# A change to a kernel

A Trainium2 kernel in Tile for eight cores. Each change is traced through the code before it is run; then its result is given, and at the end why.

## The inputs

From the reference program:

~~~python
kernel_name = 'mk_sandwich_d1_jaxref_r8_681cf9'
_drawn_inputs = setup_float32
def setup_float32(seed: int=0):
    np.random.seed(seed)
    _w = jnp.asarray
    def _L0_attn_setup():
        import jax, jax.numpy as jnp
        import numpy as np
        H = 16
        NB = 64
        NH = 6
        key = jax.random.key(0)
        k = jax.random.split(key, 6)
        E = 128
        B, S = (2, 256)
        return {'x': jax.random.normal(k[0], (B, S, E), jnp.float32), 'Wq': jax.random.normal(k[1], (E, E), jnp.float32) * E ** (-0.5), 'bq': jax.random.normal(k[2], (E,), jnp.float32) * 0.02, 'Wv': jax.random.normal(k[3], (E, E), jnp.float32) * E ** (-0.5), 'bv': jax.random.normal(k[4], (E,), jnp.float32) * 0.02, 'hyperplanes': jax.random.normal(k[5], (E // H + 1, NH), jnp.float32)}
    _L0_attn_in = _L0_attn_setup()
    def _L0_ffn_setup():
        import jax, jax.numpy as jnp
        import numpy as np
        D_IN, D_HID = (128, 512)
        def _ternary(key, shape):
            return jax.random.randint(key, shape, -1, 2).astype(jnp.float32)
        def _tlin(x, w, s):
            return jnp.einsum('bsi,oi->bso', x, w) * s
        key = jax.random.key(0)
        ks = jax.random.split(key, 12)
        inv = lambda fan: 1.0 / np.sqrt(fan).astype(np.float32)
        return {'x': jax.random.normal(ks[0], (4, 256, D_IN), dtype=jnp.float32), 'w1_w': _ternary(ks[1], (D_HID, D_IN)), 'w1_s': jax.random.uniform(ks[2], (D_HID,), dtype=jnp.float32) * inv(D_IN), 'w2_w': _ternary(ks[3], (D_HID, D_IN)), 'w2_s': jax.random.uniform(ks[4], (D_HID,), dtype=jnp.float32) * inv(D_IN), 'h1_w': _ternary(ks[5], (D_HID, D_HID)), 'h1_s': jax.random.uniform(ks[6], (D_HID,), dtype=jnp.float32) * inv(D_HID), 'h2_w': _ternary(ks[7], (D_HID, D_HID)), 'h2_s': jax.random.uniform(ks[8], (D_HID,), dtype=jnp.float32) * inv(D_HID), 'w3_w': _ternary(ks[9], (D_IN, D_HID)), 'w3_s': jax.random.uniform(ks[10], (D_IN,), dtype=jnp.float32) * inv(D_HID)}
    _L0_ffn_in = _L0_ffn_setup()
    _d = {'L0_attn_x': _L0_attn_in['x'], 'L0_attn_Wq': _L0_attn_in['Wq'], 'L0_attn_bq': _L0_attn_in['bq'], 'L0_attn_Wv': _L0_attn_in['Wv'], 'L0_attn_bv': _L0_attn_in['bv'], 'L0_attn_hyperplanes': _L0_attn_in['hyperplanes'], 'L0_ffn_w1_w': _L0_ffn_in['w1_w'], 'L0_ffn_w1_s': _L0_ffn_in['w1_s'], 'L0_ffn_w2_w': _L0_ffn_in['w2_w'], 'L0_ffn_w2_s': _L0_ffn_in['w2_s'], 'L0_ffn_h1_w': _L0_ffn_in['h1_w'], 'L0_ffn_h1_s': _L0_ffn_in['h1_s'], 'L0_ffn_h2_w': _L0_ffn_in['h2_w'], 'L0_ffn_h2_s': _L0_ffn_in['h2_s'], 'L0_ffn_w3_w': _L0_ffn_in['w3_w'], 'L0_ffn_w3_s': _L0_ffn_in['w3_s']}
    _x0 = _d['L0_attn_x']
    _d['L0_attn_x'] = jax.random.normal(jax.random.fold_in(jax.random.key(0), 1), (16, 512, 128), dtype=_x0.dtype)
    del _x0
    return _d
def setup_float32(seed=0):
    import zlib
    import numpy as np
    out = dict(_drawn_inputs(seed))
    spreads = {}
    factors = {'L0_attn_bv': 3.199}
    for name, (base, spread) in spreads.items():
        noise = np.random.default_rng([zlib.crc32(name.encode()), seed]).standard_normal(out[name].shape)
        drawn = base * np.exp(spread * noise) if base else spread * noise
        out[name] = jnp.asarray(drawn.astype(out[name].dtype))
    for name, factor in factors.items():
        out[name] = (out[name] * factor).astype(out[name].dtype)
    return out
def setup_inputs():
    return {k: jnp.asarray(v).astype(jnp.bfloat16) for k, v in setup_float32(0).items()}
~~~

## The kernel

This version passes the check below. Lines that stand in the diff are not repeated here, as marked.

~~~python
import math
from concourse import mybir
import concourse.bass as bass
ALU = mybir.AluOpType
AF = mybir.ActivationFunctionType
AX = mybir.AxisListType
BF = mybir.dt.bfloat16
F32 = mybir.dt.float32
NB_ = 2
NT = 4
NH = 16
EPS = 1e-5
BETA = math.sqrt(62.0 / math.sqrt(128.0))
def input_shard_spec():
    return {"L0_attn_x": (("core_a", "core_b", "hbm"), None, None)}
def kernel(tc, ins, outs):
    nc = tc.nc
    x_in = ins["L0_attn_x"]
    out = outs[0]
    from contextlib import ExitStack
    with ExitStack() as st:
        cp = st.enter_context(tc.sbuf_pool(name="const", bufs=1))
# ... lines 23 to 32 stand in the diff
        nc.sync.dma_start(out=x_sb[:, 0], in_=x_in[0, :, :].rearrange("(p i) e -> p i e", i=NT))
        nc.scalar.dma_start(out=wqv[:, 0], in_=ins["L0_attn_Wq"][:, :])
        nc.sync.dma_start(out=wqv[:, 1], in_=ins["L0_attn_Wv"][:, :])
        hyp = cp.tile([9, 6], BF, name="hyp")
        bqc = cp.tile([128, 1], BF, name="bqc")
        bvB = cp.tile([128, 128], BF, name="bvB")
        nc.scalar.dma_start(out=hyp[:], in_=ins["L0_attn_hyperplanes"][:, :])
        nc.sync.dma_start(out=bqc[:], in_=ins["L0_attn_bq"][:].unsqueeze(1))
# ... lines 41 to 47 stand in the diff
        idg = ident[:].rearrange("p (g r d) -> p g r d", g=4, r=4)
        ones = cp.tile([128, 128], BF, name="ones")
        nc.vector.memset(ones[:], 1.0)
        cst = cp.tile([128, 8], F32, name="cst")
        for col, val in ((0, EPS), (1, math.log(BETA)), (2, 0.0), (3, -0.5)):
            nc.vector.memset(cst[:, col:col + 1], val)
        cmat = cp.tile([128, 128], BF, name="cmat")
        nc.vector.tensor_scalar(cmat[:], ident[:], -1.0 / 128.0, None, ALU.add)
        SelL = cp.tile([128, 2, 4, 4, 32], BF, name="SelL")
        SelR = cp.tile([128, 2, 4, 4, 32], BF, name="SelR")
        selm = cp.tile([16, 4, 4, 32], BF, name="selm")
        w6 = cp.tile([128, 6], BF, name="w6")
        Vp = cp.tile([128, NB_ * NT, NH, 32], BF, name="Vp")
        bm = cp.tile([128, 16], BF, name="bm")
        HB = cp.tile([128, 16, 6], BF, name="HB")
        pw = cp.tile([96, 16], BF, name="pw")
        thr = cp.tile([96, 1], F32, name="thr")
        bq = cp.tile([128, 1], F32, name="bq")
        id62 = cp.tile([128, 128], BF, name="id62")
        lones = cp.tile([128, 1], F32, name="lones")
# ... lines 68 to 75 stand in the diff
                nc.tensor.transpose(tp[:, 128 * j:128 * j + 128], wqv[:, j], ident[:])
            wT = wp.tile([128, 256], BF, name="wT", bufs=1)
            nc.scalar.copy(wT[:], tp[:, 0:256])
            ps = psS()
            nc.tensor.matmul(ps[:, 0:256], lhsT=cmat[:], rhs=wT[:], start=True, stop=True)
# ... lines 81 to 109 stand in the diff
                             start=True, stop=True, skip_group_check=True)
            nc.vector.tensor_tensor(HB[:], bm[:].unsqueeze(2).to_broadcast([128, 16, 6]),
# ... lines 112 to 125 stand in the diff
            nc.gpsimd.tensor_tensor(sb4, sb4, id4[:, :, 0:8].unsqueeze(1).to_broadcast([128, 4, 4, 8]), ALU.add)
            nc.gpsimd.tensor_copy(selbv[:, :, :, 8], id4[:, :, 8].unsqueeze(1).to_broadcast([128, 4, 4]))
            nc.gpsimd.memset(Vp[:, NT:], 0.0)
            nc.gpsimd.memset(Vp[:, NT:, :, 8:9], 1.0)
        def layernorm_stats(src, nt, name, bias_col, use_pool=False):
            mv = wp.tile([128, nt, 2], F32, name=name + "mv")
            for i in range(nt):
                stt = wp.tile([128, 6], F32, name=name + "st", bufs=4)
                nc.vector.bn_stats(stt[:], src(i))
                nc.vector.bn_aggr(mv[:, i], stt[:])
            rs = wp.tile([128, nt], F32, name=name + "rs")
            if use_pool:
                ve = wp.tile([128, nt], F32, name=name + "ve")
                nc.gpsimd.tensor_scalar(ve[:], mv[:, :, 1], EPS, None, ALU.add)
                nc.gpsimd.tensor_tensor(rs[:], ve[:], cst[:, 3:4].to_broadcast([128, nt]), ALU.pow)
            else:
                ln = wp.tile([128, nt], F32, name=name + "ln")
# ... lines 143 to 153 stand in the diff
            if eng == 0:
                nc.scalar.activation(L[:], ps[:], AF.Identity, bias=lones[:])
# ... lines 156 to 164 stand in the diff
            R = cp.tile([128, 512], BF, name="R_%d_%d" % (b, g))
            if eng == 0:
                nc.scalar.copy(R[:], ps[:])
            else:
                nc.vector.tensor_copy(R[:], ps[:])
            S["R"][g] = R
# ... lines 171 to 180 stand in the diff
            rsh = wp.tile([128, NT], BF, name="rsh")
# ... lines 182 to 262 stand in the diff
            rsv = wp.tile([128, NT], F32, name="rsv")
# ... lines 264 to 275 stand in the diff
                nc.tensor.matmul(mp[0:16, 128 * i:128 * i + 128], lhsT=mn[:, i], rhs=ident[:], start=(i == 0), stop=(i == 3), skip_group_check=True)
            mrow = wp.tile([16, 512], BF, name="mrow")
# ... lines 278 to 346 stand in the diff
            t = wp.tile([128, NT, 128], F32, name="lt")
            for i in range(NT):
                nc.vector.tensor_scalar(t[:, i], O[:, NT * b + i], mv[:, i, 0:1], rs[:, i:i + 1], ALU.subtract, ALU.mult)
            nc.gpsimd.tensor_tensor(x1[:, NT * b:NT * b + NT], t[:], x_sb[:, b], ALU.add)
            mv, rs = layernorm_stats(lambda i: x1[:, NT * b + i], NT, "l3", 2)
# ... lines 352 to 358 stand in the diff
        w1T = cp.tile([128, 4, 128], BF, name="w1T")
        w2T = cp.tile([128, 4, 128], BF, name="w2T")
        h1T = cp.tile([128, 4, 512], BF, name="h1T")
        h2T = cp.tile([128, 4, 512], BF, name="h2T")
# ... lines 363 to 369 stand in the diff
            nc.scalar.copy(w1T[:].rearrange("p m o -> p (m o)"), tp[:, 0:512])
            nc.scalar.copy(w2T[:].rearrange("p m o -> p (m o)"), tp[:, 512:1024])
# ... lines 372 to 386 stand in the diff
        gT = cp.tile([128, 4, NB_, 512], BF, name="ff", bufs=2)
        h1o = cp.tile([128, 4, NB_, 512], BF, name="ff", bufs=2)
        h2o = cp.tile([128, 4, NB_, 512], BF, name="ff", bufs=2)
# ... lines 390 to 409 stand in the diff
                for k in range(4):
                    nc.tensor.matmul(ps[:, 128 * i:128 * i + 128], lhsT=h2o[:, k, b, 128 * i:128 * i + 128], rhs=w3T[:, k],
                                     start=(i == 0 and k == 0), stop=(i == 3 and k == 3), skip_group_check=True)
            mv, rs = layernorm_stats(lambda i: ps[:, 128 * i:128 * i + 128], NT, "l4", 2, use_pool=True)
            t = wp.tile([128, NT, 128], F32, name="lt4")
            for i in range(NT):
                nc.vector.tensor_scalar(t[:, i], ps[:, 128 * i:128 * i + 128], mv[:, i, 0:1], rs[:, i:i + 1], ALU.subtract, ALU.mult)
            nc.vector.tensor_tensor(yo[:, NT * b:NT * b + NT], t[:], x1[:, NT * b:NT * b + NT], ALU.add)
        def drain(gen):
            for _ in gen:
                pass
        sc_b = cp.tile([128, 17], BF, name="sc_b")
        sc = cp.tile([128, 17], F32, name="sc")
        w1n = cp.tile([128, 4, 128], BF, name="w1n")
        w2n = cp.tile([128, 4, 128], BF, name="w2n")
        h1n = cp.tile([128, 4, 512], BF, name="h1n")
        h2n = cp.tile([128, 4, 512], BF, name="h2n")
        w3n = cp.tile([128, 512], BF, name="w3n")
        def load_weights():
            nc.sync.dma_start(out=w1n[:], in_=ins["L0_ffn_w1_w"][:, :].rearrange("(m p) i -> p m i", p=128))
            nc.sync.dma_start(out=w2n[:], in_=ins["L0_ffn_w2_w"][:, :].rearrange("(m p) i -> p m i", p=128))
            nc.sync.dma_start(out=h1n[:], in_=ins["L0_ffn_h1_w"][:, :].rearrange("(m p) i -> p m i", p=128))
            nc.sync.dma_start(out=h2n[:], in_=ins["L0_ffn_h2_w"][:, :].rearrange("(m p) i -> p m i", p=128))
            nc.sync.dma_start(out=w3n[:], in_=ins["L0_ffn_w3_w"][:, :])
            for k, n in enumerate(("w1_s", "w2_s", "h1_s", "h2_s")):
# ... lines 435 to 469 stand in the diff
            ffn_h(gT, h1T, h1o, 8, b)
        for b in range(NB_):
            ffn_h(h1o, h2T, h2o, 12, b)
            ffn_out(b)
        every = cp.tile([128, 8, NB_ * NT * 128], BF, name="big", bufs=2)
        with tc.collective(replica_groups=[list(range(8))], shared_outs=[every[:]], sems=1) as cc:
            (recv,) = cc.sems
            inc = cc.remote_dma_broadcast_einops(every[:], yo[:].rearrange("p t e -> p (t e)"), remote_sem=recv, repeat="R p f -> S p R f")
            cc.wait_inc(recv, 16, acquire=[every[:]])
        ov = out[:, :, :].rearrange("(r b) (p i) e -> p r b i e", b=NB_, i=NT)
        ev = every[:].rearrange("p r (b i e) -> p r b i e", b=NB_, i=NT)
        for r in range(8):
            eng = nc.sync if r % 2 == 0 else nc.scalar
            eng.dma_start(out=ov[:, r].rearrange("p b i e -> p b (i e)"), in_=ev[:, r].rearrange("p b i e -> p b (i e)"))
~~~

## The check

Each version is built for the chip and then run in the instruction-level simulator with its race detector on. The run must end, and the outputs must be finite and agree with the reference within bounds. A version can fail by a data race, a semaphore race, a deadlock, NaN or inf, wrong values, a read of memory that it has not written, or a refusal by the build. The simulator fills memory that was never written with NaN and refuses most reads of bytes that still belong to an earlier tile. Tile gives a tile its slot at its first write; tiles of one tag take their slots in the order in which the code first writes them, while other ready work may be reordered; a deadlock over slots is found when the kernel is built.

## Change 1, to the kernel above

~~~diff
--- before.py
+++ after.py
@@ -23,10 +23,10 @@
         wp = st.enter_context(tc.sbuf_pool(name="work", bufs=2))
         pp = st.enter_context(tc.psum_pool(name="ps", bufs=1))
         dp = st.enter_context(tc.tile_pool(name="dram", bufs=1, space=bass.MemoryType.DRAM))
-        def psA():
-            return pp.tile([128, 2, 512], F32, name="a", bufs=2)
         def psS(dt=F32):
-            return pp.tile([128, 512 if dt == F32 else 1024], dt, name="s", bufs=4)
+            return pp.tile([128, 512 if dt == F32 else 1024], dt, name="s", bufs=7)
+        def psM(dt=F32):
+            return pp.tile([128, 512 if dt == F32 else 1024], dt, name="m", bufs=1)
         nc.scalar.preload_act_table_set("natural_log_exp_and_others")
         x_sb = cp.tile([128, NB_, NT, 128], BF, name="x_sb")
         wqv = cp.tile([128, 2, 128], BF, name="wqv")
@@ -41,7 +41,7 @@
         nc.sync.dma_start(out=x_sb[:, 1], in_=x_in[1, :, :].rearrange("(p i) e -> p i e", i=NT))
         nc.sync.dma_start(out=bvB[:], in_=ins["L0_attn_bv"][:].partition_broadcast(128))
         ident = cp.tile([128, 128], BF, name="ident")
-        nc.vector.memset(ident[:], 0.0)
+        nc.gpsimd.memset(ident[:], 0.0)
         nc.gpsimd.affine_select(out=ident[:], in_=ident[:], compare_op=ALU.not_equal, fill=1.0, base=0,
                                 pattern=[[-1, 128]], channel_multiplier=1)
         id4 = ident[:].rearrange("p (r k) -> p r k", r=4)
@@ -68,8 +68,35 @@
         selbv = cp.tile([128, 4, 4, 9], BF, name="selbv")
         wh = cp.tile([128, 256], BF, name="wh")
         wl = cp.tile([128, 128], BF, name="wl")
+        rep8 = cp.tile([8, 16, 8], BF, name="rep8")
+        hrep = cp.tile([9, 16, 6], BF, name="hrep")
         O = cp.tile([128, NB_ * NT, 128], F32, name="O")
         x1 = cp.tile([128, NB_ * NT, 128], F32, name="x1")
+        def consts_0():
+            for n in range(6):
+                nc.gpsimd.memset(w6[:, n:n + 1], float(2 ** n))
+            nc.vector.memset(SelL[:], 0.0)
+            nc.vector.memset(SelR[:], 0.0)
+            nc.vector.memset(Vp[:, 0:NT], 0.0)
+            nc.vector.memset(Vp[:, 0:NT, :, 8:9], 1.0)
+            nc.gpsimd.memset(selm[:], 0.0)
+            nc.vector.tensor_scalar(cmat[:], ident[:], -1.0 / 128.0, None, ALU.add)
+            with nc.allow_low_precision(reason="one nonzero term"):
+                nc.vector.tensor_reduce(out=bm[:], in_=ident[:].rearrange("p (h d) -> p h d", d=8), axis=AX.X, op=ALU.add)
+            for c in (0, 1):
+                nc.gpsimd.tensor_copy(SelL[:, 0, :, :, 8 * c:8 * c + 8], idg)
+            nc.gpsimd.tensor_copy(SelL[:, 1, :, :, 16:24], idg)
+            pwt = cp.tile([96, 16, 6], BF, name="pwt")
+            nc.gpsimd.tensor_tensor(pwt[:], ident[0:96, 0:96].rearrange("p (h n) -> p h n", n=6),
+                                    w6[0:96].unsqueeze(1).to_broadcast([96, 16, 6]), ALU.mult)
+            nc.vector.tensor_reduce(out=lones[:], in_=id4[:, :, 24:25], axis=AX.XY, op=ALU.add)
+            nc.vector.tensor_copy(rep8[:], ident[0:8, 0:8].unsqueeze(1).to_broadcast([8, 16, 8]))
+            for c in (0, 2):
+                nc.gpsimd.tensor_copy(SelR[:, 0, :, :, 8 * c:8 * c + 8], idg)
+            nc.gpsimd.tensor_copy(SelR[:, 1, :, :, 8:16], idg)
+            nc.gpsimd.tensor_copy(selm[:, :, :, 24], ident[0:16, 0:16].rearrange("p (g r) -> p g r", g=4))
+            with nc.allow_low_precision(reason="one nonzero term"):
+                nc.vector.tensor_reduce(out=pw[:], in_=pwt[:], axis=AX.X, op=ALU.add)
         def consts_w():
             tp = psS(BF)
             for j in range(2):
@@ -81,29 +108,9 @@
             nc.scalar.copy(wh[:], ps[:, 0:256])
             nc.vector.tensor_tensor(wl[:], ps[:, 0:128], wh[:, 0:128], ALU.subtract)
         def consts_a():
-            with nc.allow_low_precision(reason="one nonzero term"):
-                nc.vector.tensor_reduce(out=bm[:], in_=ident[:].rearrange("p (h d) -> p h d", d=8), axis=AX.X, op=ALU.add)
-            for n in range(6):
-                nc.gpsimd.memset(w6[:, n:n + 1], float(2 ** n))
-            pwt = cp.tile([96, 16, 6], BF, name="pwt")
-            nc.gpsimd.tensor_tensor(pwt[:], ident[0:96, 0:96].rearrange("p (h n) -> p h n", n=6),
-                                    w6[0:96].unsqueeze(1).to_broadcast([96, 16, 6]), ALU.mult)
-            with nc.allow_low_precision(reason="one nonzero term"):
-                nc.vector.tensor_reduce(out=pw[:], in_=pwt[:], axis=AX.X, op=ALU.add)
             nc.vector.tensor_scalar(bq[:], bqc[:], BETA, None, ALU.mult)
-            nc.gpsimd.memset(SelL[:], 0.0)
-            for c in (0, 1):
-                nc.gpsimd.tensor_copy(SelL[:, 0, :, :, 8 * c:8 * c + 8], idg)
-            nc.gpsimd.tensor_copy(SelL[:, 1, :, :, 16:24], idg)
-            nc.vector.tensor_copy(lones[:], ones[:, 0:1])
-            nc.vector.tensor_reduce(out=lones[:], in_=id4[:, :, 24:25], axis=AX.XY, op=ALU.add)
-            nc.gpsimd.memset(Vp[:, 0:NT], 0.0)
-            nc.gpsimd.memset(Vp[:, 0:NT, :, 8:9], 1.0)
+            nc.vector.tensor_copy(hrep[:], hyp[:].unsqueeze(1).to_broadcast([9, 16, 6]))
             ps = psS()
-            rep8 = cp.tile([8, 16, 8], BF, name="rep8")
-            hrep = cp.tile([9, 16, 6], BF, name="hrep")
-            nc.vector.tensor_copy(rep8[:], ident[0:8, 0:8].unsqueeze(1).to_broadcast([8, 16, 8]))
-            nc.vector.tensor_copy(hrep[:], hyp[:].unsqueeze(1).to_broadcast([9, 16, 6]))
             nc.tensor.matmul(ps[:, 0:6], lhsT=rep8[:].rearrange("p h d -> p (h d)"), rhs=hyp[0:8, :],
                              start=True, stop=True, skip_group_check=True)
             nc.tensor.matmul(ps[0:96, 6:7], lhsT=hrep[:].rearrange("p h n -> p (h n)"), rhs=ident[0:9, 8:9],
@@ -112,14 +119,7 @@
                                     ps[:, 0:6].unsqueeze(1).to_broadcast([128, 16, 6]), ALU.mult)
             nc.vector.tensor_scalar(thr[:], ps[0:96, 6:7], -BETA, None, ALU.mult)
         def consts_b():
-            nc.gpsimd.memset(SelR[:], 0.0)
-            for c in (0, 2):
-                nc.gpsimd.tensor_copy(SelR[:, 0, :, :, 8 * c:8 * c + 8], idg)
-            nc.gpsimd.tensor_copy(SelR[:, 1, :, :, 8:16], idg)
-            nc.gpsimd.memset(selm[:], 0.0)
-            nc.gpsimd.tensor_copy(selm[:, :, :, 24], ident[0:16, 0:16].rearrange("p (g r) -> p g r", g=4))
-            nc.vector.tensor_scalar(id62[:], ident[:], 1.0 / 62.0, None, ALU.mult)
-        def consts_c():
+            nc.gpsimd.tensor_scalar(id62[:], ident[:], 1.0 / 62.0, 1.0, ALU.mult, ALU.mult)
             sb4 = selbv[:, :, :, 0:8]
             nc.gpsimd.tensor_tensor(sb4, bvB[:].rearrange("p (g r d) -> p g r d", g=4, r=4),
                                     id4[:, :, 8:9].unsqueeze(1).to_broadcast([128, 4, 4, 8]), ALU.mult)
@@ -143,11 +143,11 @@
                 nc.scalar.activation(ln[:], mv[:, :, 1], AF.Ln, bias=cst[:, 0:1])
                 nc.scalar.activation(rs[:], ln[:], AF.Exp, bias=cst[:, bias_col:bias_col + 1], scale=-0.5)
             return mv, rs
-        st_b = [dict(L=[None] * 4, R=[None] * 4) for _ in range(NB_)]
+        st_b = [dict(L=[None] * 4, R=[None] * 4, H=[None] * 4) for _ in range(NB_)]
         bk_dram = [dp.tile([16, 512], BF, name="bkd%d" % b) for b in range(NB_)]
-        def build_L(b, g, eng):
+        def build_L(b, g, eng, psf=None):
             S = st_b[b]
-            ps = psS()
+            ps = (psf or psM)()
             nc.tensor.matmul(ps[:], lhsT=SelL[:, 0, g].rearrange("p r k -> p (r k)"), rhs=S["HI"][:], start=True, stop=False)
             nc.tensor.matmul(ps[:], lhsT=SelL[:, 1, g].rearrange("p r k -> p (r k)"), rhs=S["LO"][:], start=False, stop=True)
             L = cp.tile([128, 512], BF, name="L_%d_%d" % (b, g))
@@ -156,9 +156,12 @@
             else:
                 nc.vector.tensor_scalar(L[:], ps[:], lones[:], None, ALU.add)
             S["L"][g] = L
-        def build_R(b, g, eng):
+            H = cp.tile([128, 512], BF, name="H_%d_%d" % (b, g))
+            nc.gpsimd.tensor_scalar(H[:], L[:], 1.0 / 62.0, 1.0, ALU.mult, ALU.mult)
+            S["H"][g] = H
+        def build_R(b, g, eng, psf=None):
             S = st_b[b]
-            ps = psS()
+            ps = (psf or psM)()
             nc.tensor.matmul(ps[:], lhsT=SelR[:, 0, g].rearrange("p r k -> p (r k)"), rhs=S["HI"][:], start=True, stop=False)
             nc.tensor.matmul(ps[:], lhsT=SelR[:, 1, g].rearrange("p r k -> p (r k)"), rhs=S["LO"][:], start=False, stop=False)
             nc.tensor.matmul(ps[:], lhsT=selm[:, g].rearrange("p r k -> p (r k)"), rhs=S["mrow"][:], start=False, stop=True)
@@ -171,10 +174,10 @@
         def prep(b):
             S = st_b[b]
             first = b == 0
+            tp = psS(BF)
+            for i in range(NT):
+                nc.tensor.transpose(tp[:, 128 * i:128 * i + 128], x_sb[:, b, i], ident[:])
             mv, rs = layernorm_stats(lambda i: x_sb[:, b, i], NT, "l1", 1)
-            tp = psS(BF)
-            for i in range(NT):
-                nc.tensor.transpose(tp[:, 128 * i:128 * i + 128], x_sb[:, b, i], ident[:])
             xT = wp.tile([128, 512], BF, name="xT")
             nc.scalar.copy(xT[:], tp[:, 0:512])
             yield
@@ -182,81 +185,80 @@
             rsl = wp.tile([128, NT], BF, name="rsl")
             nc.vector.tensor_copy(rsh[:], rs[:])
             nc.vector.tensor_tensor(rsl[:], rs[:], rsh[:], ALU.subtract)
-            dg = wp.tile([128, 2, NT, 128], BF, name="dg")
+            dg = wp.tile([128, 2, NT, 128], BF, name="dg", bufs=1)
             for k, r_ in enumerate((rsh, rsl)):
                 nc.vector.tensor_tensor(dg[:, k], ident[:].unsqueeze(1).to_broadcast([128, NT, 128]),
                                         r_[:].unsqueeze(2).to_broadcast([128, NT, 128]), ALU.mult)
+            yield
+            pr = psS()
+            nc.tensor.matmul(pr[:], lhsT=wh[:, 0:128], rhs=xT[:], start=True, stop=False)
+            nc.tensor.matmul(pr[:], lhsT=wl[:], rhs=xT[:], start=False, stop=True)
             rb_ps = psS()
             for k in range(2):
                 nc.tensor.matmul(rb_ps[:], lhsT=ones[:], rhs=dg[:, k].rearrange("p t e -> p (t e)"), start=(k == 0), stop=(k == 1))
-            rsB = wp.tile([128, 512], F32, name="rsB")
+            rsB = wp.tile([128, 512], F32, name="rsB", bufs=1)
             nc.scalar.copy(rsB[:], rb_ps[:])
-            pr = psS()
-            nc.tensor.matmul(pr[:], lhsT=wh[:, 0:128], rhs=xT[:], start=True, stop=False)
-            nc.tensor.matmul(pr[:], lhsT=wl[:], rhs=xT[:], start=False, stop=True)
-            Pf = wp.tile([128, 512], F32, name="Pf")
+            yield
+            Pf = wp.tile([128, 512], F32, name="Pf", bufs=1)
             nc.vector.tensor_tensor(Pf[:], rsB[:], pr[:], ALU.mult)
-            yield
             HI = cp.tile([128, 512], BF, name="HI%d" % b)
             LO = cp.tile([128, 512], BF, name="LO%d" % b)
             S["HI"], S["LO"] = HI, LO
             nc.scalar.activation(HI[:], Pf[:], AF.Identity, bias=bq[:])
+            yield
             nc.vector.scalar_tensor_tensor(LO[:], Pf[:], bq[:], HI[:], ALU.add, ALU.subtract)
             bp = psS()
             nc.tensor.matmul(bp[0:96, :], lhsT=HB[:].rearrange("p h n -> p (h n)"), rhs=HI[:], start=True, stop=False)
             nc.tensor.matmul(bp[0:96, :], lhsT=HB[:].rearrange("p h n -> p (h n)"), rhs=LO[:], start=False, stop=True)
+            sq = wp.tile([128, 512], BF, name="sq", bufs=1)
+            nc.scalar.activation(sq[:], HI[:], AF.Square)
+            yield
             bits = wp.tile([96, 512], BF, name="bits")
             nc.vector.tensor_scalar(bits[:], bp[0:96, :], thr[:], None, ALU.is_ge)
-            yield
+            if first:
+                build_L(b, 0, 0, psS)
             bt_ps = psS()
             for i in range(NT):
                 nc.tensor.matmul(bt_ps[:, 16 * i:16 * i + 16], lhsT=bits[:, 128 * i:128 * i + 128], rhs=pw[:], start=(i == 0), stop=(i == 3), skip_group_check=True)
+            bk = psS()
+            nc.tensor.matmul(bk[0:16, :], lhsT=pw[:], rhs=bits[:], start=True, stop=True)
             bt = cp.tile([128, NT, 16], F32, name="bt%d" % b)
             nc.vector.tensor_copy(bt[:], bt_ps[:, 0:64].rearrange("p (t h) -> p t h", h=16))
             S["bt"] = bt
-            Bb = cp.tile([128, NH, 512], BF, name="big", bufs=2)
-            S["Bb"] = Bb
-            if first:
-                for q in range(2):
-                    A = psA()
-                    for j in range(2):
-                        h = 2 * q + j
-                        nc.tensor.matmul(A[:, j], lhsT=pw[:, h:h + 1].to_broadcast([96, 128]), rhs=bits[:], start=True, stop=True)
-                    nc.scalar.copy(Bb[:, 2 * q:2 * q + 2], A[:])
-            bk = psS()
-            nc.tensor.matmul(bk[0:16, :], lhsT=pw[:], rhs=bits[:], start=True, stop=True)
             bkr = wp.tile([16, 512], BF, name="bkr")
             nc.scalar.copy(bkr[:], bk[0:16, :])
             nc.sync.dma_start(out=bk_dram[b][:], in_=bkr[:])
+            Bb = cp.tile([128, NH, 512], BF, name="big", bufs=2)
+            S["Bb"] = Bb
             for g in range(1 if first else 0, 4):
                 nc.sync.dma_start(out=Bb[:, 4 * g:4 * g + 4], in_=bk_dram[b][4 * g:4 * g + 4, :].partition_broadcast(128))
-            build_L(b, 0, 1 if first else 0)
+            if first:
+                for h in range(4):
+                    ps = psS()
+                    nc.tensor.matmul(ps[:], lhsT=pw[:, h:h + 1].to_broadcast([96, 128]), rhs=bits[:], start=True, stop=True)
+                    nc.scalar.copy(Bb[:, h], ps[:])
             yield
             pm = wp.tile([128, 2], F32, name="pm")
             nc.vector.tensor_reduce(out=pm[:, 0:1], in_=HI[:], axis=AX.X, op=ALU.max)
             nc.vector.tensor_reduce(out=pm[:, 1:2], in_=HI[:], axis=AX.X, op=ALU.min)
-            sq = wp.tile([128, 512], BF, name="sq")
-            nc.scalar.activation(sq[:], HI[:], AF.Square)
-            c1 = wp.tile([128, 512], BF, name="c1")
-            c2 = wp.tile([128, 512], BF, name="c2")
+            c1 = wp.tile([128, 512], BF, name="c1", bufs=1)
+            c2 = wp.tile([128, 512], BF, name="c2", bufs=1)
             nc.vector.tensor_scalar(c1[:], HI[:], pm[:, 0:1], None, ALU.mult)
             nc.vector.tensor_scalar(c2[:], HI[:], pm[:, 1:2], None, ALU.mult)
             nc.vector.tensor_tensor(c1[:], c1[:], c2[:], ALU.max)
             yield
+            es = psS()
             ct = psS(BF)
-            es = psS()
+            for i in range(NT):
+                nc.tensor.matmul(es[:, 16 * i:16 * i + 16], lhsT=sq[:, 128 * i:128 * i + 128], rhs=bm[:], start=(i == 0), stop=(i == 3), skip_group_check=True)
             for i in range(NT):
                 nc.tensor.transpose(ct[:, 128 * i:128 * i + 128], c1[:, 128 * i:128 * i + 128], ident[:])
-            for i in range(NT):
-                nc.tensor.matmul(es[:, 16 * i:16 * i + 16], lhsT=sq[:, 128 * i:128 * i + 128], rhs=bm[:], start=(i == 0), stop=(i == 3), skip_group_check=True)
             em = wp.tile([128, NT * 16], F32, name="em")
             nc.vector.tensor_reduce(out=em[:], in_=ct[:, 0:512].rearrange("p (k d) -> p k d", d=8), axis=AX.X, op=ALU.max)
             nc.vector.tensor_tensor(em[:], em[:], es[:, 0:64], ALU.max)
             mn = wp.tile([128, NT, 16], BF, name="mn")
             nc.vector.tensor_scalar(mn[:].rearrange("p t h -> p (t h)"), em[:], -63.0 / 62.0, -5.0, ALU.mult, ALU.add)
-            set_mrow(b, mn)
-            yield
-            build_R(b, 0, 0)
+            yield
             vps = psS()
             for i in range(NT):
                 nc.tensor.matmul(vps[:, 128 * i:128 * i + 128], lhsT=xT[:, 128 * i:128 * i + 128], rhs=wh[:, 128:256], start=(i == 0), stop=(i == 3), skip_group_check=True)
@@ -264,12 +266,9 @@
             nc.vector.tensor_scalar(rsv[:], rs[:], 1.0 / BETA, None, ALU.mult)
             nc.vector.tensor_tensor(Vp[:, NT * b:NT * b + NT, :, 0:8], rsv[:].unsqueeze(2).unsqueeze(3).to_broadcast([128, NT, 16, 8]),
                                     vps[:].rearrange("p (t h d) -> p t h d", t=4, d=8), ALU.mult)
-            yield
-            for g in range(1, 4):
-                build_L(b, g, 0)
-                yield
-                build_R(b, g, 0)
-                yield
+            set_mrow(b, mn)
+            if first:
+                build_R(b, 0, 0, psS)
         def set_mrow(b, mn):
             mp = psS()
             for i in range(NT):
@@ -278,69 +277,75 @@
             nc.scalar.copy(mrow[:], mp[0:16, :])
             st_b[b]["mrow"] = mrow
         OFF = (0, 512, 896, 1152)
-        def s_step(b, g, half, i, Ms):
+        SYM = {(g, half): half == 0 for g in range(4) for half in range(2)}
+        scur = {}
+        mcur = {}
+        Ecur = {}
+        units = [(b, g, half, i) for b in range(NB_) for g in range(4) for i in range(NT) for half in range(2)]
+        def do_s(u):
+            if u >= len(units):
+                return
+            b, g, half, i = units[u]
             S = st_b[b]
             L = S["L"][g]
-            w = 512 - 128 * i
+            sym = SYM[g, half]
+            c0 = 128 * i if sym else 0
+            w = 512 - c0
+            if sym and i == 0:
+                for j in range(2):
+                    mcur[b, g, half, j] = wp.tile([128, 1280], BF, name="M", bufs=6)
             sp = []
             for j in range(2):
                 r = 2 * half + j
                 rr = slice(32 * r, 32 * r + 8)
                 ps = psS()
-                nc.tensor.matmul(ps[:, 0:w], lhsT=L[rr, 128 * i:128 * i + 128], rhs=L[rr, 128 * i:512], start=True, stop=True)
+                nc.tensor.matmul(ps[:, 0:w], lhsT=L[rr, 128 * i:128 * i + 128], rhs=L[rr, c0:512] if sym else S["H"][g][rr, :], start=True, stop=True)
                 sp.append(ps)
             for j in range(2):
                 h = 4 * g + 2 * half + j
-                nc.vector.scalar_tensor_tensor(Ms[j][:, OFF[i]:OFF[i] + w], S["Bb"][:, h, 128 * i:512], S["bt"][:, i, h:h + 1], sp[j][:, 0:w],
-                                               ALU.is_equal, ALU.mult)
-        def a_step(b, g, half, i, Ms):
+                dst = mcur[b, g, half, j][:, OFF[i]:OFF[i] + w] if sym else sp[j][:]
+                nc.vector.scalar_tensor_tensor(dst, S["Bb"][:, h, c0:512], S["bt"][:, i, h:h + 1], sp[j][:, 0:w], ALU.is_equal, ALU.mult)
+            scur[u] = sp
+        def do_a(u):
+            b, g, half, i = units[u]
             S = st_b[b]
             L, R = S["L"][g], S["R"][g]
-            A = psA()
+            sym = SYM[g, half]
+            A = [psS() for _ in range(2)] if sym else scur[u]
             for j in range(2):
                 r = 2 * half + j
                 rr = slice(32 * r, 32 * r + 25)
-                nc.tensor.matmul(A[:, j], lhsT=L[rr, 128 * i:128 * i + 128], rhs=R[rr, :], start=True, stop=False, skip_group_check=True)
+                nc.tensor.matmul(A[j][:], lhsT=L[rr, 128 * i:128 * i + 128], rhs=R[rr, :], start=sym, stop=not sym, skip_group_check=True)
+            if sym:
+                for j in range(2):
+                    M = mcur[b, g, half, j]
+                    for k in range(i):
+                        o = OFF[k] + 128 * (i - k)
+                        nc.tensor.matmul(A[j][:, 128 * k:128 * k + 128], lhsT=M[:, o:o + 128], rhs=id62[:], start=False, stop=False, skip_group_check=True)
+                    nc.tensor.matmul(A[j][:, 128 * i:512], lhsT=id62[:], rhs=M[:, OFF[i]:OFF[i] + 512 - 128 * i], start=False, stop=True, skip_group_check=True)
             for j in range(2):
-                for k in range(i):
-                    o = OFF[k] + 128 * (i - k)
-                    nc.tensor.matmul(A[:, j, 128 * k:128 * k + 128], lhsT=Ms[j][:, o:o + 128], rhs=id62[:], start=False, stop=False, skip_group_check=True)
-                nc.tensor.matmul(A[:, j, 128 * i:512], lhsT=id62[:], rhs=Ms[j][:, OFF[i]:OFF[i] + 512 - 128 * i], start=False, stop=True, skip_group_check=True)
-            return A
-        def av_step(b, g, Es):
-            OT = psS()
+                E = wp.tile([128, 512], BF, name="E", bufs=24)
+                nc.scalar.activation(E[:], A[j][:], AF.Exp)
+                Ecur[b, g, i, 2 * half + j] = E
+        def av_steps(b, g):
+            OT = psM()
             for i in range(NT):
                 for r in range(4):
-                    nc.tensor.matmul(OT[32 * r:32 * r + 32, :], lhsT=Vp[:, NT * b + i, 4 * g + r, :], rhs=Es[4 * (r // 2) + i][:, r % 2],
+                    nc.tensor.matmul(OT[32 * r:32 * r + 32, :], lhsT=Vp[:, NT * b + i, 4 * g + r, :], rhs=Ecur[b, g, i, r][:],
                                      start=(i == 0), stop=(i == NT - 1), skip_group_check=True)
             OTs = wp.tile([128, 512], BF, name="OTs")
             nc.scalar.copy(OTs[:], OT[:])
-            ot = psS()
+            yield
+            ot = psM()
             otv = ot[:].rearrange("p (t r k) -> p t r k", t=4, r=4)
             for i in range(NT):
                 nc.tensor.matmul(otv[:, i, :, 0:9], lhsT=OTs[:, 128 * i:128 * i + 128], rhs=selbv[:, g], start=(i == 0), stop=(i == 3), skip_group_check=True)
+            yield
             rec = wp.tile([128, NT, 4], F32, name="rec")
             nc.vector.reciprocal(rec[:], otv[:, :, :, 8])
             nc.vector.tensor_tensor(O[:, NT * b:NT * b + NT, 32 * g:32 * g + 32].rearrange("p t (r d) -> p t r d", d=8),
                                     otv[:, :, :, 0:8], rec[:].unsqueeze(3).to_broadcast([128, NT, 4, 8]), ALU.mult)
-        units = [(b, g, half, i) for b in range(NB_) for g in range(4) for half in range(2) for i in range(NT)]
-        mcur = {}
-        def getM(u):
-            b, g, half, i = units[u]
-            key = (b, g, half)
-            if key not in mcur:
-                mcur[key] = [wp.tile([128, 1280], BF, name="M", bufs=6) for _ in range(2)]
-            return mcur[key]
-        def do_s(u):
-            if u < len(units):
-                s_step(*units[u], getM(u))
-        Ecur = {}
-        def do_a(u):
-            b, g, half, i = units[u]
-            A = a_step(b, g, half, i, getM(u))
-            E = wp.tile([128, 2, 512], BF, name="E", bufs=12)
-            nc.scalar.activation(E[:], A[:], AF.Exp)
-            Ecur.setdefault((b, g), []).append(E)
+            yield
         xn2T = cp.tile([128, NB_, 512], BF, name="xn2T")
         def post_attn(b):
             mv, rs = layernorm_stats(lambda i: O[:, NT * b + i], NT, "l2", 2)
@@ -352,7 +357,7 @@
             xn = wp.tile([128, NT, 128], BF, name="xn2")
             for i in range(NT):
                 nc.vector.tensor_scalar(xn[:, i], x1[:, NT * b + i], mv[:, i, 0:1], rs[:, i:i + 1], ALU.subtract, ALU.mult)
-            tp = psS(BF)
+            tp = psM(BF)
             for i in range(NT):
                 nc.tensor.transpose(tp[:, 128 * i:128 * i + 128], xn[:, i], ident[:])
             nc.vector.tensor_copy(xn2T[:, b], tp[:, 0:512])
@@ -363,7 +368,7 @@
         w3T = cp.tile([128, 4, 128], BF, name="w3T")
         def prep_weights():
             nc.gpsimd.tensor_scalar(w3n[:], w3n[:], sc[:, 16:17], 1.0, ALU.mult, ALU.mult)
-            tp = psS(BF)
+            tp = psM(BF)
             for m in range(4):
                 nc.tensor.transpose(tp[:, 128 * m:128 * m + 128], w1n[:, m], ident[:])
                 nc.tensor.transpose(tp[:, 512 + 128 * m:640 + 128 * m], w2n[:, m], ident[:])
@@ -372,15 +377,14 @@
             yield
             for (src, dst) in ((h1n, h1T), (h2n, h2T)):
                 for k2 in range(2):
-                    tp = psS(BF)
+                    tp = psM(BF)
                     for kk in range(2):
                         k = 2 * k2 + kk
                         for m in range(4):
                             nc.tensor.transpose(tp[:, 512 * kk + 128 * m:512 * kk + 128 * m + 128], src[:, m, 128 * k:128 * k + 128], ident[:])
+                    nc.scalar.copy(dst[:, 2 * k2:2 * k2 + 2].rearrange("p k o -> p (k o)"), tp[:])
                     yield
-                    nc.scalar.copy(dst[:, 2 * k2:2 * k2 + 2].rearrange("p k o -> p (k o)"), tp[:])
-            yield
-            tp = psS(BF)
+            tp = psM(BF)
             for k in range(4):
                 nc.tensor.transpose(tp[:, 128 * k:128 * k + 128], w3n[:, 128 * k:128 * k + 128], ident[:])
             nc.scalar.copy(w3T[:].rearrange("p k o -> p (k o)"), tp[:, 0:512])
@@ -390,20 +394,20 @@
         yo = cp.tile([128, NB_ * NT, 128], BF, name="yo")
         def ffn_a(b):
             for m in range(4):
-                ps = psA()
-                nc.tensor.matmul(ps[:, 0], lhsT=w1T[:, m], rhs=xn2T[:, b], start=True, stop=True)
-                nc.tensor.matmul(ps[:, 1], lhsT=w2T[:, m], rhs=xn2T[:, b], start=True, stop=True)
+                ps = [psS()[:], psS()[:]]
+                nc.tensor.matmul(ps[0], lhsT=w1T[:, m], rhs=xn2T[:, b], start=True, stop=True)
+                nc.tensor.matmul(ps[1], lhsT=w2T[:, m], rhs=xn2T[:, b], start=True, stop=True)
                 s = wp.tile([128, 512], BF, name="silu", bufs=3)
-                nc.scalar.activation(s[:], ps[:, 0], AF.Silu, scale=sc[:, m:m + 1])
-                nc.vector.scalar_tensor_tensor(gT[:, m, b], ps[:, 1], sc[:, 4 + m:5 + m], s[:], ALU.mult, ALU.mult)
+                nc.scalar.activation(s[:], ps[0], AF.Silu, scale=sc[:, m:m + 1])
+                nc.vector.scalar_tensor_tensor(gT[:, m, b], ps[1], sc[:, 4 + m:5 + m], s[:], ALU.mult, ALU.mult)
         def ffn_h(src, wT, dst, sbase, b):
             for m2 in range(2):
-                ps = psA()
                 for mm in range(2):
+                    ps = psS()
                     m = 2 * m2 + mm
                     for k in range(4):
-                        nc.tensor.matmul(ps[:, mm], lhsT=wT[:, k, 128 * m:128 * m + 128], rhs=src[:, k, b], start=(k == 0), stop=(k == 3))
-                    nc.scalar.activation(dst[:, m, b], ps[:, mm], AF.Gelu, scale=sc[:, sbase + m:sbase + m + 1])
+                        nc.tensor.matmul(ps[:], lhsT=wT[:, k, 128 * m:128 * m + 128], rhs=src[:, k, b], start=(k == 0), stop=(k == 3))
+                    nc.scalar.activation(dst[:, m, b], ps[:], AF.Gelu, scale=sc[:, sbase + m:sbase + m + 1])
         def ffn_out(b):
             ps = psS()
             for i in range(NT):
@@ -435,35 +439,64 @@
                 nc.sync.dma_start(out=sc_b[:, 4 * k:4 * k + 4], in_=ins["L0_ffn_" + n][:].rearrange("(m p) -> p m", p=128))
             nc.sync.dma_start(out=sc_b[:, 16:17], in_=ins["L0_ffn_w3_s"][:].unsqueeze(1))
             nc.gpsimd.tensor_copy(sc[:], sc_b[:])
-        p0 = prep(0)
-        next(p0)
-        consts_w()
-        consts_a()
-        next(p0)
-        next(p0)
-        next(p0)
-        consts_b()
-        drain(p0)
-        consts_c()
-        load_weights()
-        p1 = prep(1)
-        pwg = prep_weights()
-        LA = 2
-        for u in range(LA):
-            do_s(u)
-        for u in range(len(units)):
-            do_s(u + LA)
-            do_a(u)
-            b, g, half, i = units[u]
-            if half == 1 and i == 3:
-                av_step(b, g, Ecur[(b, g)])
-                if g == 3:
-                    post_attn(b)
-            if b == 0 and u >= 3:
-                next(p1, None)
-            if b == 1 and u >= 36 and u % 2 == 0:
-                next(pwg, None)
-        drain(pwg)
+        ET = mybir.EngineType
+        with tc.manual_schedule(engines={ET.PE, ET.DVE, ET.Activation, ET.Pool, ET.SP}):
+            consts_0()
+            p0 = prep(0)
+            p1 = prep(1)
+            next(p0)
+            consts_w()
+            next(p0)
+            consts_a()
+            next(p0)
+            next(p1)
+            next(p0)
+            next(p0)
+            next(p1)
+            next(p0)
+            next(p1)
+            next(p0)
+            next(p1)
+            consts_b()
+            next(p0)
+            drain(p0)
+            fifo = []
+            def builds(b, gs):
+                for g in gs:
+                    build_L(b, g, 0)
+                    yield
+                    build_R(b, g, 0)
+                    yield
+            def gsteps(fn, *args):
+                fn(*args)
+                yield
+            fifo.append(builds(0, range(1, 4)))
+            fifo.append(p1)
+            fifo.append(gsteps(load_weights))
+            fifo.append(builds(1, range(0, 4)))
+            def misc():
+                while fifo:
+                    try:
+                        next(fifo[0])
+                        return
+                    except StopIteration:
+                        fifo.pop(0)
+            LA = 2
+            for u in range(LA):
+                do_s(u)
+            for u in range(len(units)):
+                do_s(u + LA)
+                do_a(u)
+                misc()
+                b, g, half, i = units[u]
+                if half == 1 and i == 3:
+                    fifo.insert(0, av_steps(b, g))
+                    if g == 3:
+                        fifo.insert(1, gsteps(post_attn, b))
+                    if b == 1 and g == 0:
+                        fifo.append(prep_weights())
+            while fifo:
+                misc()
         for b in range(NB_):
             ffn_a(b)
         for b in range(NB_):
~~~

### Trace

1. The diff in order, without judgement:
   - PSUM tag "a" (2 tiles of 2 banks) goes, "s" grows from 4 to 7 and "m" with 1 is new.
   - `ident` is zeroed on Pool. `consts_0` gathers constant building, and rep8/hrep move out of `consts_a`.
   - `build_L` adds tiles `H_b_g`, and both builders take a PSUM source argument.
   - `prep` is re-cut into nine stages, and dg, rsB, Pf, sq, c1 and c2 drop to one buffer.
   - Units run i outside half. Half 1 uses an unsymmetric path written in place in PSUM. E becomes 24 one-bank tiles.
   - `av_steps` is a generator. post_attn, weight prep and FFN change PSUM tags.
   - The startup and main loop sit in `manual_schedule` over five engines, fed by `fifo`.

2. Space. PSUM: 7 + 1 tiles of 2 KiB fill exactly 8 banks. `psA` has no remaining printed caller, since ffn_a, ffn_h, prep and `do_a` all moved. SBUF per partition: H adds 8 × 1024 = 8192 B. Saved are dg 2048, rsB 2048, Pf 2048, and sq, c1, c2 at 1024 each, 9216 B in all. E stays at 24 × 1024 = 12 × 2048. The net is 1024 B less.

3. Constants. SelL: vector memset, then Pool copies of `idg`. `pwt` reads `w6` and `ident`, both written earlier on Pool. `bm` is written in `consts_0` before HB reads it in `consts_a`. `lones` loses its copy from `ones`, but the reduce writes the whole [128,1]. `cmat` is written twice with equal values. `selbv` is built in `consts_b`, ahead of the first `av_steps`. `Vp[:, NT:]` is zeroed there too, ahead of p1's last stage. The low-precision reductions stay inside `allow_low_precision`. Pool touches only SBUF in these lines.

4. Startup order. p0 stages against the rest: p0-1, consts_w, p0-2, consts_a, p0-3, p1-1, p0-4, p0-5, p1-2, p0-6, p1-3, p0-7, p1-4, consts_b, p0-8, then the drain runs p0-9. `wh` exists before stage 3 reads it, `bq` before stage 4, HB before stage 5. No `next` meets a finished generator.

5. Do the single buffers stall a fixed order? `dg`: p0's last reader is in p0-3, p1 writes in p1-2, later. `rsB`: p0 reads at p0-4, p1 writes at p1-3. `Pf`: p0 reads at p0-5, p1 writes at p1-4. `sq`: p0 reads at p0-8, p1 writes at p1-5 inside the loop, and c1/c2 follow likewise. Each releaser precedes its successor.

6. Unsymmetric path, unit 1 (b 0, g 0, half 1, i 0). `do_s` runs `lhsT=L[rr, 0:128], rhs=S["H"][g][rr, :]` with start=True into 512 columns and 128 partitions, so all written-bits there are set. The vector instruction then writes `sp[j][:]` over itself, F32, with one PSUM input and Bb in SBUF. `do_a` adds L·R with start=False. Would that overwrite the masked term? The Trainium skill's PSUM page states that VectorE writes neither set nor clear the bits, and a matmul without `first_mm` adds where the bit is set. No other tile holds that bank meanwhile, so the sum is S·mask/62 plus L·R.

7. Is the value the same as before? The symmetric path multiplies M by id62 = 1/62, transposing for k < i. The other path computes all 512 query columns directly, with H = L/62 rounded to bf16, compared against `Bb[:, h, 0:512]` and `bt[:, i, h]`. H carries a bf16 rounding of one small term, and the old M was rounded to bf16 as well. H is written on Pool in `build_L` before any unit of that g, and row slices 32r..32r+8 match between L and H.

8. Slots of "s" under a fixed PE order. s0 takes 0,1; s1 takes 2,3; s2 takes 4,5. do_a(0) takes 6 and one slot freed by s0's vector reads. do_s(3) takes the other s0 slot and needs one more. Must that be a slot of s1, which lives until do_a(1), later on PE? That would be a cycle under strict rotation. Allocation is from free slots: s2's two are freed by vector instructions already issued and do_a(0)'s by its Exp, so s1 need not yield. A middle trip, do_s(u+2) symmetric and do_a(u) symmetric: 2 held by an unsymmetric unit, 2 new s, 2 for A make 6 of 7.

9. p1's tiles across yields. p1-5 leaves `bp` live over one unit. The trip that allocates `bp` has 2 unsymmetric + 2 s + 2 A + bp = 7, which fits. Stage 6 reads bp into `bits` before the remaining allocations wait on anything later.

10. fifo by hand. u=0..5: builds of b 0, g 1..3. u=6: p1-5; u=7: p1-6, then `av_steps(0,0)` goes in front. u=8..10 run it; u=11, 12 run p1-7, p1-8; u=13 finishes p1 and loads weights. u=14, 15: L and R for (1,0). u=19..23 and 27 build the rest. do_s(32) is called at u=30, after L_1_0 and H_1_0. do_s(8) at u=6 follows L_0_1 at u=0. Every producer precedes its reader.

11. "m" with one slot. `ot` lives from the second to the third av step; misc only advances `fifo[0]`, and inserts happen 8 units apart while av needs 3, so nothing allocates "m" between. prep_weights copies now stand before each yield, so its tile is never held across an inserted av step. That moved line settles it.

12. E and M. A group writes 16 E; the next group's first unit writes 2, then the av matmuls read all 16. The 25th tile comes at its fifth unit, after those readers. M: two tiles per (b,g), six slots, so three groups; columns `OFF[k]` are filled by earlier do_s of the same group.

13. Tail. post_attn(0) runs at u=35 after four av groups of b 0. prep_weights starts at u=43 and ends at u=51, the remaining fifo is drained, and the FFN allocates "s" pairs with immediate readers. `every` takes the first "big" slot after Bb of b 0; its remote ordering lies in `tc.collective`, unchanged here.

14. Weighing. No race, unwritten read or illegal operand appears in the printed lines. The riskiest access is the in-place PSUM write followed by `start=sym` False, closed by the start=True matmul of `do_s` setting every bit in that bank. The next risk is slot order for "s", closed by s2's already issued vector reads. The forecast is a pass.

Verdict before the run: it passes the check (chance of passing: 81 in 100).

### Result

The version passed the check.

## Why change 1 passed

A near version deadlocked:

~~~text
concourse.bass_interp.DeadlockException: Deadlock detected!
Tile m_1582 (needed by I-1583, InstMatmult from kernel.py::334) is waiting for a slot of tag 'm' (without tag= or offset=, a tile's tag is its name) of pool 'ps' (bufs=1); all of that tag's slots are held by m_1557.
If the tiles on a line above must be live at the same time, raise bufs= for their tag or give some of them another tag.
Core 0, ins I-1584, InstMatmult from kernel.py::334 deadlocked waiting for instruction I-1583, InstMatmult from kernel.py::334 to start in instruction I-1584
[cut]
~~~

From that version to this one:

~~~diff
--- before.py
+++ after.py
@@ -383,6 +383,6 @@
                         for m in range(4):
                             nc.tensor.transpose(tp[:, 512 * kk + 128 * m:512 * kk + 128 * m + 128], src[:, m, 128 * k:128 * k + 128], ident[:])
+                    nc.scalar.copy(dst[:, 2 * k2:2 * k2 + 2].rearrange("p k o -> p (k o)"), tp[:])
                     yield
-                    nc.scalar.copy(dst[:, 2 * k2:2 * k2 + 2].rearrange("p k o -> p (k o)"), tp[:])
             tp = psM(BF)
             for k in range(4):
~~~

The easiest place to break is tag `m`, with `bufs=1`, under `manual_schedule`, where PE and ACT keep the printed order. `prep_weights` takes the one slot and yields, and `fifo.insert(0, av_steps(b, g))` can put another taker in front of it.

By hand: the generator is appended at u=39 and runs its first part at u=43, after three av steps. It fills one h tile at each of u=44, 45, 46 and 47. At u=47 `av_steps(1, 1)` is inserted, so u=48 runs `OT = psM()`.

In this version `nc.scalar.copy(dst[:, 2 * k2:2 * k2 + 2]...` stands before the `yield`, so the copy that releases the fourth tile is issued before OT's matmul.

The near version copied after the `yield`. The fourth tile was still held, and its copy came only at u=51, behind `nc.scalar.copy(OTs[:], OT[:])` on ACT, which needs OT. The message agrees: `m_1582`, needed by matmul I-1583, waits for the one slot held by `m_1557`. Counting lines from the hunk headers, `kernel.py::334` is the OT matmul. That `m_1557` is the fourth h tile is likely, from the count; the message does not name it.

The deciding rule comes from the code and the message: with one slot and a fixed order, the release must not be issued behind work that needs the next taker.

The trace in hindsight. Step 11 decided it: it found the copies before each yield and named the moved line. It did not give the units: the fourth h tile falls at u=47, just ahead of `OT` at u=48. Steps 2, 4, 10 and 12 recount correctly, including 9216 B saved against 8192 B added and the 25th E at the fifth unit.

Step 13 is false in "the FFN allocates "s" pairs": only `ffn_a` takes two; `ffn_h` and `ffn_out` take one at a time. Its end of `prep_weights` at u=51 is right: by the hunk headers the w3T copy is the generator's last line. Step 1 calls the E tiles "one-bank", but they come from `wp`, an SBUF pool, and take 1024 B per partition.

The pass settles the doubts on `s` slots in steps 8 and 9 and the in-place PSUM sum of step 6, for the simulator; a chip run is not run.

To carry over. When a fixed schedule interleaves generators sharing a one-slot tag, check at every `yield` that the tile's last reader is already issued, counting the trips at which another taker of that tag can be inserted in front.
